# A change to a kernel

A Trainium2 kernel in raw Bass. Each change is traced through the code before it is run; then its result is given, and at the end why.

## The inputs

From the reference program:

~~~python
kernel_name = 'mk_xattn_ffn_d1_seqx_r4_42dba7'
~~~

The reference program's inputs, by name, type and shape:

~~~text
x: float32 [4, 512, 512]
ctx_2048: float32 [4, 512, 512]
L0_xattn_q_w: float32 [512, 2048]
L0_xattn_q_b: float32 [2048]
L0_xattn_k_w: float32 [512, 2048]
L0_xattn_k_b: float32 [2048]
L0_xattn_v_w: float32 [512, 2048]
L0_xattn_v_b: float32 [2048]
L0_xattn_ki_w: float32 [512, 2048]
L0_xattn_ki_b: float32 [2048]
L0_xattn_vi_w: float32 [512, 2048]
L0_xattn_vi_b: float32 [2048]
L0_xattn_o_w: float32 [2048, 512]
L0_xattn_o_b: float32 [512]
L0_xattn_nq_s: float32 [2048]
L0_xattn_nkt_s: float32 [2048]
L0_xattn_nki_s: float32 [2048]
L0_ffn_w1: float32 [1408, 512]
L0_ffn_w2: float32 [512, 1408]
L0_ffn_w3: float32 [1408, 512]
~~~

## The kernel

This version passes the check below. Parts that the changes do not touch are left out, as marked.

~~~python
from contextlib import ExitStack
import concourse.bass as bass
from concourse import mybir
ALU = mybir.AluOpType
ACT = mybir.ActivationFunctionType
F32 = mybir.dt.float32
F16 = mybir.dt.float16
BF16 = mybir.dt.bfloat16
U32 = mybir.dt.uint32
AX = mybir.AxisListType
RMAX = bass.bass_isa.ReduceOp.max
RADD = bass.bass_isa.ReduceOp.add
P = 128
NB, S, D = 4, 512, 512
H, DH = 16, 128
INNER = H * DH
N_IMG = 257
NT = S // P
# ... lines 19 to 25 left out
NU = H * NT
EPS_RMS, EPS_LN, EPS_Q = 1e-6, 1e-5, 1e-5
SX = 1024.0
SP_ = 4096.0
# ... lines 30 to 35 left out
GROUPS = ((0, N_IMG), (N_IMG, S))
def build(nc, x, ctx_in, q_w, q_b, k_w, k_b, v_w, v_b, ki_w, ki_b, vi_w, vi_b, o_w, o_b,
          nq_s, nkt_s, nki_s, w1, w2, w3, out):
    ctx = ExitStack()
    with ctx:
        def sb(name, shape, dt):
            return ctx.enter_context(nc.sbuf_tensor(name, shape, dt))
# ... lines 43 to 50 left out
        qt = sb("qt", [P, 2, H, S], F16)
        kt = sb("kt", [P, 2, H, S], F16)
        vt = sb("vt", [P, 2, NT, INNER], F16)
        ws = sb("ws", [P, 4, 2, NK, 512], F16)
        xc = sb("xc", [P, 2, 2, NK, S], F16)
        xt = xc[:, 0]
        ct = xc[:, 1]
        buf = sb("buf", [P, 8, 512], F32)
        bufa = buf[:, 0:4, :]
        bufb = buf[:, 4:8, :]
        pt = sb("pt", [P, 2, 2 * NT, S], F16)
        wide = sb("wide", [P, 4, 512], F32)
        p16 = wide[:, :, :].bitcast(F16)
        rtmp = wide[:, 1:4, :]
        cl_rows = wide[0:NB, 0, :]
        xres = sb("xres", [P, NT, D], F32)
        acc_q = sb("acc_q", [P, 512], F32)
        vrow = acc_q[0:NB, :]
        acc_k = sb("acc_k", [P, 512], F32)
        rob = sb("rob", [P, 2, 512], F32)
        rkb = rob[:, 0, :]
        obb = rob[:, 1, :]
        junk = rob[:, :, :].bitcast(BF16)
        ob_row = sb("ob_row", [1, 512], F32)
        ident = sb("ident", [P, P], F32)
        ones = sb("ones", [P, P], F32)
        identb = sb("identb", [P, P], BF16)
        unmagic = sb("unmagic", [P, 1], F32)
        magic = sb("magic", [P, 1], F32)
        par_rows = buf[:, 7, 0:P]
        par = sb("par", [P, 8, H], F32)
        bvo = sb("bvo", [P, H], F32)
        clf = sb("clf", [P, NK * NB], F32)
        clt = sb("clt", [P, 2, NK * NB], F16)
        csc = sb("csc", [P, 2], F32)
        csv = sb("csv", [P, NC], F32)
        stat = sb("stat", [P, 28], F32)
        astat = sb("astat", [P, 28], F32)
        fb = sb("fb", [P, 28], F32)
        uw = sb("uw", [P, 28], F32)
        sw = sb("sw", [P, 28], F32)
        wmx = sb("wmx", [P, 4], F32)
        mx = sb("mx", [P, 24], F32)
        amx = sb("amx", [P, 24], F32)
        msc = sb("msc", [P, 3], F32)
        isc = sb("isc", [P, 3], F32)
        pfn = sb("pfn", [P, 3], F32)
        sc = sb("sc", [P, 24], F32)
        gsc = sb("gsc", [P, 5], F32)
        nuw = sb("nuw", [P, 3, H], F32)
        nb = sb("nb", [P, 3, H], F32)
        sqs = sb("sqs", [P, 3, NC], F32)
        svs = sb("svs", [P, NC, 2], F32)
        sos = sb("sos", [P, 2, 2], F32)
        avec = sb("avec", [P, 3, H], F32)
        bvec = sb("bvec", [P, 3, H], F32)
        bvs = sb("bvs", [P, 2, H], F16)
        bsc = sb("bsc", [P, 2], F32)
        bso = sb("bso", [P, 2, 2], F32)
        lnst = sb("lnst", [P, NT, 6], F32)
        lnag = sb("lnag", [P, NT, 2], F32)
        lnr = sb("lnr", [P, 4, NT], F32)
        rest = sb("rest", [P, NT, 6], F32)
        lnm = sb("lnm", [P, TILES, 2], F32)
        lnf = sb("lnf", [P, 5, TILES], F32)
        rq = sb("rq", [P, 4, NT], F32)
        fmx = sb("fmx", [P, 6], F32)
        ffac = sb("ffac", [P, 3, TILES], F32)
        fhs = sb("fhs", [P, 2], F32)
        smax = sb("smax", [P, 8, 2], F32)
# ... lines 121 to 126 stand in the diff
        vt_flat = vt[:, :, :, :].rearrange("p a t n -> p (a t n)")
        vt_raw = vt_flat.bitcast(F32)
        pt_flat = pt[:, :, :, :].rearrange("p a t s -> p (a t s)")
        UNIT = [halves(vt_raw[:, j * 2048:(j + 1) * 2048]) for j in range(4)]
        UNIT.append(halves(xres[:, :, :].rearrange("p t n -> p (t n)")))
        UNIT.append(halves(wide[:, :, :].rearrange("p t n -> p (t n)")))
        def head_unit(buf_, c):
            return buf_[:, :, c * HC:(c + 1) * HC, :].bitcast(F32).rearrange("p a h s -> p a (h s)")
        c_rows = [vt_raw[:, 0:2048].rearrange("p (t n) -> p t n", t=NT),
                  vt_raw[:, 6144:8192].rearrange("p (t n) -> p t n", t=NT)]
        def c_raw(b):
            return c_rows[min(b, 1)]
        x_kt = head_unit(kt, 0).rearrange("p a (t n) -> p a t n", t=2)
        def x_tile(b, t):
            return x_kt[:, t // 2, t % 2, :] if b else c_rows[1][:, t, :]
        def x_loaded(b):
            return 16 + 32 * b
        f_raw = vt_raw[:, 0:NK * F]
        f_tern = pt_flat.bitcast(BF16)[:, 0:NK * F]
        f_turned = vt_flat.bitcast(BF16)[:, 0:NK * F]
        fw = kt[:, :, :, :].rearrange("p a h s -> p (a h s)").bitcast(BF16)
        xall = vt_raw.rearrange("p (t n) -> p t n", t=TILES)
        qf = qt[:, :, :, :].rearrange("p a h s -> p (a h s)")
        fo = [0]
        def carve(cols, dt):
            n = cols * (2 if dt == F32 else 1)
            v = qf[:, fo[0]:fo[0] + n].bitcast(dt)
            fo[0] += n
            return v
        x_first = xc[:, 0].rearrange("p a k n -> p (a k n)").bitcast(F32).rearrange("p (t n) -> p t n", t=NT)
        w1t = fw[:, 0:NK * F]
        w2t = ws[:, :, :, :, :].rearrange("p s a k n -> p (s a k n)").bitcast(BF16)[:, 0:NK * F]
        w3t = fw[:, NK * F:2 * NK * F]
        f_x = buf[:, 0, :]
        f_xr = buf[:, 1, :]
        f_xq = buf[:, 2, 0:256].bitcast(BF16)
        f_xqt = buf[:, 2, 256:512].bitcast(BF16)
        f_sg = carve(F, F32)
        f_h = carve(F, F32)
        f_h2 = carve(F, F32)
        f_hq = carve(F, BF16)
        f_hqt = carve(F, BF16)
        f_y = carve(512, F32)
        f_d = wide[:, 0, :]
        psum = pb("psum", [P, 8, 512])
        bank = [psum[:, i, :] for i in range(8)]
        c_bank = [bank[5], bank[6], bank[7], bank[4]]
        def x_bank(b, k):
            return bank[k % 3] if b else c_bank[k]
        s_const = sem("constants_made")
        s_identb = sem("bf16_identity_made")
        s_rawl = [sem(f"raw_chunk_loaded_in_unit{i}") for i in range(6)]
        s_qraw = [sem(f"q_w_chunk{c}_loaded") for c in range(NC)]
        s_kraw = [sem(f"k_w_chunk{c}_loaded") for c in range(NC)]
        s_par = sem("parameter_rows_loaded")
        s_clr = sem("last_image_keys_loaded")
        s_part = sem("parameters_transposed")
        s_parc = sem("parameters_kept")
        s_pmx = sem("parameter_maxima_made")
        s_pamx = sem("parameter_maxima_reduced")
        s_clm = sem("last_image_keys_maximum_made")
        s_obl = sem("o_bias_loaded")
        s_obm = sem("o_bias_multiplied")
        s_obr = sem("o_bias_row_summed")
# ... lines 191 to 238 left out
        s_exp = sem("exponentials_made")
        s_rec = sem("sums_inverted")
        s_srp = sem("inverted_sums_scaled")
        s_phi = sem("probabilities_of_image_high_made")
        s_pht = sem("probabilities_of_text_high_made")
# ... lines 244 to 356 left out
        LAG_MAX, LAG_REC, LAG_LOW = 1, 2, 4
# ... lines 358 to 413 left out
        def _(sp):
# ... lines 415 to 533 left out
                sp.wait_ge(s_ssq, 2 * b + 1)
                load_row(b, 0)
                sp.wait_ge(s_qk, 32 * b + 32)
                load(WV, 1)
                load(WVI, 1)
            def load_row(b, c):
                if b == 1 and c == 0:
                    sp.wait_ge(s_vls, 16 * NC)
                sp.wait_ge(s_rlo, 4 * b + c)
                sp.dma_start(vrow[0:1, :], v_last[b:b + 1, c * 512:(c + 1) * 512]).then_inc(s_vll, 16)
            def store_rows(c):
                sp.wait_ge(s_vle, c + 1)
                sp.dma_start(v_last[:, c * 512:(c + 1) * 512], vrow).then_inc(s_vls, 16)
            def row(b, c):
                if b == 0:
                    store_rows(c)
                elif c:
                    load_row(b, c)
            def core(b):
                for u in range(NU):
                    n = NU * b + u
                    if u == 0:
                        row(b, 0)
                    if u == 1:
                        row(b, 1)
                    if u == 7:
                        row(b, 2)
                    if u == 15:
                        row(b, 3)
                    if u == 36 and b < NB - 1:
                        sp.wait_ge(s_smm, NU * b + 16)
                        load_x_raw(b + 1)
                    h, i = u // NT, u % NT
                    if i == 0:
                        wait(sp, s_pv, H * b + h - 1)
                    sp.wait_ge(s_plo, n + 1)
                    sp.dma_start_transpose(pt[:, h % 2, :, i * P:(i + 1) * P], p16[:, n % 4, :])\
                      .then_inc(s_pt[n % 8], 16)
            for b in range(NB):
                if b == 0:
                    first_head()
                else:
                    head(b)
                core(b)
            xall_b = xall.rearrange("p (b t) n -> p b t n", b=NB)
            x_mid_b = x_mid.rearrange("b p t n -> p b t n")
            sp.dma_start(x_first, x_mid_b[:, 0]).then_inc(s_xfirst, 16)
            sp.wait_ge(s_raw, NB * NU)
            sp.dma_start(w1t, ffn_t[0, :, :]).then_inc(s_fw[0], 16)
            sp.dma_start(w3t, ffn_t[1, :, :]).then_inc(s_fw[1], 16)
            sp.wait_ge(s_op, 16 * NB - 8)
            sp.dma_start(w2t, ffn_t[2, :, :]).then_inc(s_fw[2], 16)
            sp.wait_ge(s_pv, NB * H)
            sp.dma_start(xall_b[:, 0], x_mid_b[:, 0]).then_inc(s_xall[0], 16)
            sp.dma_start(xall_b[:, 1:NB - 1], x_mid_b[:, 1:NB - 1]).then_inc(s_xall[1], 16)
            sp.wait_ge(s_lnm, 8 * NB)
            sp.dma_start(xall_b[:, NB - 1], xres[:, :, :]).then_inc(s_xall[2], 16)
            with sp.Fori(0, TILES) as t:
                rwait(sp, s_fy, t + 1 + CR1)
                sp.dma_start(out_view[bass.ds(t, 1)].rearrange("t p n -> (t p) n"), f_y).then_inc(s_fout, 16)
            sp.wait_ge(s_fout, 16 * TILES + 1)
        @block.gpsimd
        def _(pool):
            pool.memset(ident[:, :], 0.0).then_inc(s_const, 1)
# ... lines 598 to 603 stand in the diff
            pool.wait_ge(s_const, 3)
            pool.tensor_copy(identb[:, :], ident[:, :]).then_inc(s_identb, 1)
            for s, n in ((s_fout, CR1), (s_fxr, CR1), (s_fxq, CR1), (s_fy, CR1)):
                pool.sem_inc(s, n)
            def context_max(b):
                pool.wait_ge(s_cmx, b + 1)
                pool.partition_all_reduce(amx[:, 17:18], mx[:, 17:18], P, RMAX).then_inc(s_camx, 1)
            def statistics(c0, c1, op):
                pool.partition_all_reduce(astat[:, c0:c1], stat[:, c0:c1], P, op).then_inc(s_arq, 1)
            def qk_high(b, ph, j):
                n = 32 * b + 16 * ph + j
                pool.wait_ge(s_qkt, n + 1)
                if ph and j % 2:
                    pool.wait_ge(s_ktc, 8 * b + j // 2 + 1)
                pool.tensor_copy((qt, kt)[ph][:, 0, j, :], bufa[:, j % 4, :]).then_inc(s_qkh, 1)
            def add_bias(b):
                pool.wait_ge(s_xres, 16 * b + 16)
                for t in range(NT):
                    pool.tensor_tensor(xres[:, t, :], xres[:, t, :], obb, ALU.add).then_inc(s_xob, 1)
            def head(b):
                for j in range(H):
                    qk_high(b, 0, j)
                    if j == 2:
                        context_max(b)
                    if j == 5 and b:
                        pool.wait_ge(s_fsum, b)
                        pool.partition_all_reduce(amx[:, b - 1:b], mx[:, b - 1:b], P, RADD).then_inc(s_famx, 1)
                    if b == 0 and j == 7:
                        pool.wait_ge(s_dst, 4)
                        statistics(4, 8, RMAX)
                    if b == 0 and j == 11:
                        pool.wait_ge(s_dst, 8)
                        statistics(8, 12, RMAX)
                if b == 0:
                    pool.wait_ge(s_ast, 6)
                    statistics(20, 22, RADD)
                for j in range(H):
                    qk_high(b, 1, j)
                    if b == 0 and j == 7:
                        pool.wait_ge(s_ast, 8)
                        statistics(24, 26, RADD)
                    if b == 0 and j == 11:
                        pool.wait_ge(s_ast, 12)
                        statistics(12, 16, RADD)
                if b == 0:
                    pool.wait_ge(s_ast, 16)
                    statistics(16, 20, RADD)
                else:
                    add_bias(b)
            def core(b):
                for s in range(NU + LAG_REC):
                    u = s - LAG_MAX
                    if 0 <= u < NU:
                        n = NU * b + u
                        pool.wait_ge(s_raw, n + 1)
                        pool.tensor_scalar(snmax[:, n % 8, :], smax[:, n % 8, :], -1.0, None, ALU.mult)\
                            .then_inc(s_rdy, 1)
# ... lines 661 to 673 stand in the diff
                    add_bias(0)
            pool.wait_ge(s_ast, 4)
            statistics(0, 4, RADD)
            pool.wait_ge(s_pmx, 1)
            pool.partition_all_reduce(amx[:, 9:17], mx[:, 9:17], P, RMAX).then_inc(s_pamx, 1)
            pool.wait_ge(s_clm, 1)
            pool.partition_all_reduce(amx[:, 23:24], mx[:, 23:24], P, RMAX).then_inc(s_pamx, 1)
            for b in range(NB):
                head(b)
                core(b)
            def x_quant(t):
                rwait(pool, s_fa, (t + 1) * FA_PER)
                rwait(pool, s_fxq, t + CR1)
                pool.tensor_scalar(f_xr, f_x, fhs[:, 0:1], MAGIC, ALU.mult, ALU.add).then_inc(s_fxr, 1)
                rwait(pool, s_fxr, t * 2 + 1 + CR1)
                pool.tensor_scalar(f_xr, f_xr, MAGIC + 127.0, MAGIC - 128.0, ALU.min, ALU.max).then_inc(s_fxr, 1)
                rwait(pool, s_fxr, t * 2 + 2 + CR1)
                rwait(pool, s_fxe, t + CR1)
                pool.tensor_scalar(f_xq, f_xr, MAGIC, None, ALU.subtract).then_inc(s_fxq, 1)
            def final(t):
                rwait(pool, s_fyr, t + 1 + CR1)
                rwait(pool, s_fout, 16 * t + CR1)
                pool.tensor_tensor(f_y, f_d, xrow(t), ALU.add).then_inc(s_fy, 1)
            def body(t):
                if inside(t - 3):
                    final(t - 3)
                if inside(t + 2):
                    x_quant(t + 2)
            x_quant(0)
            x_quant(1)
            ffn_tiles(pool, body)
        @block.scalar
        def _(act):
            for s, n in ((s_fxe, CR1), (s_he, CR1), (s_hq, CR1), (s_fyr, CR1)):
                act.sem_inc(s, n)
            for v in range(8):
                act.dma_start(par_rows[v * H:(v + 1) * H, :],
# ... lines 711 to 717 stand in the diff
                col = STAT_COL[w, c]
                act.wait_ge(loaded, value)
                wait(act, s_ast, n_ast[0])
                act.activation(halves(junk.rearrange("p a n -> p (a n)")), chunk, ACT.Square, scale=2.0 ** -20,
                               accum_out=stat[:, col:col + 1]).then_inc(s_ast, 1)
                n_ast[0] += 1
            def split_high(n):
                w, c, t = SPLITS[n]
                chunk, loaded, value = source(w, c)
                act.wait_ge(loaded, value)
                act.wait_ge(s_sw, SW_OF[w, c])
                before = [e[2] for e in SPLITS[:n]].count(t)
                if before:
                    act.wait_ge(s_wst[t], 16 * before)
                if n in SPLIT_FREE:
                    act.wait_ge(s_qk, SPLIT_FREE[n])
                col = STAT_COL[w, c]
                act.activation(split_target(n, 0), chunk, ACT.Identity, scale=sw[:, col:col + 1]).then_inc(s_whi, 1)
            def x_high(b):
                for k in range(NK):
                    act.wait_ge(s_itr, b * 8 + k + 1)
                    act.activation(xt[:, 0, k, :], x_bank(b, k), ACT.Identity, scale=SX).then_inc(s_ihi, 1)
            def context_high(b):
                act.wait_ge(s_ccs, b + 1)
                for k in range(NK):
                    act.wait_ge(s_itr, b * 8 + 4 + k + 1)
                    act.activation(ct[:, 0, k, :], c_bank[k], ACT.Identity, scale=sc[:, 0:1]).then_inc(s_ihi, 1)
            def layernorm_root(b):
                act.wait_ge(s_lvar, b + 1)
                act.activation(lnr[:, 0, :], lnag[:, :, 1], ACT.Sqrt).then_inc(s_sql, 1)
            def q_tile(b, j):
                n, i, c = 32 * b + j, j % 4, j // HC
                act.wait_ge(s_qk, n + 1)
                wait(act, s_qkl, n - 3)
                act.activation(bufa[:, i, :], bank[i], ACT.Identity, scale=avec[:, 0, j:j + 1],
                               bias=bvec[:, 0, j:j + 1]).then_inc(s_qkt, 1)
                wait(act, s_acc, n - 3)
                act.activation(bufb[:, i, :], bank[i], ACT.Square, scale=sqs[:, 0, c:c + 1],
                               bias=par[:, V_QB, j:j + 1]).then_inc(s_qks, 1)
            def k_tile(b, j):
                n, i, c = 32 * b + 16 + j, j % 4, j // HC
                act.wait_ge(s_qk, n + 1)
                act.wait_ge(s_qkl, n - 3)
                if j % 2:
                    act.wait_ge(s_ktc, 8 * b + j // 2 + 1)
                    act.activation(bufa[:, i, 0:N_IMG], bank[i][:, 0:N_IMG], ACT.Identity,
                                   scale=avec[:, 2, j:j + 1], bias=bvec[:, 2, j:j + 1]).then_inc(s_qkt, 1)
                else:
                    act.activation(bufa[:, i, 0:N_IMG], bank[i][:, 0:N_IMG], ACT.Identity,
                                   scale=avec[:, 2, j:j + 1], bias=bvec[:, 2, j:j + 1])
                    act.activation(bufa[:, i, N_IMG:S], bank[i][:, N_IMG:S], ACT.Identity,
                                   scale=avec[:, 1, j:j + 1], bias=bvec[:, 1, j:j + 1]).then_inc(s_qkt, 1)
                act.wait_ge(s_acc, n - 3)
                act.activation(bufb[:, i, 0:N_IMG], bank[i][:, 0:N_IMG], ACT.Square,
                               scale=sqs[:, 2, c:c + 1], bias=par[:, V_KIB, j:j + 1])
                act.activation(bufb[:, i, N_IMG:S], bank[i][:, N_IMG:S], ACT.Square,
                               scale=sqs[:, 1, c:c + 1], bias=par[:, V_KB, j:j + 1]).then_inc(s_qks, 1)
            def head(b):
                if b == 0:
                    split_high(0)
                    split_high(1)
                    act.wait_ge(s_scq, 1)
                else:
                    act.wait_ge(s_plo, NU * b)
# ... lines 782 to 874 left out
            def core(b):
# ... lines 876 to 884 left out
                for s in range(N_SLOTS):
                    u = s - LAG_MAX
                    if 0 <= u < NU:
                        n = NU * b + u
                        act.wait_ge(s_rdy, n + 1)
                        for k, (c0, c1) in enumerate(GROUPS):
                            e = act.activation(buf[:, n % 8, c0:c1], buf[:, n % 8, c0:c1], ACT.Exp,
                                               bias=snmax[:, n % 8, k:k + 1], accum_out=ssum[:, n % 8, k:k + 1])
                        e.then_inc(s_exp, 1)
                    weights(b, s)
                    u = s - LAG_REC
                    if 0 <= u < NU:
                        n = NU * b + u
                        act.wait_ge(s_srp, n + 1)
                        if n >= 4:
                            act.wait_ge(s_pt[(n - 4) % 8], 16 * ((n - 4) // 8 + 1))
                        act.activation(p16[:, n % 4, 0:N_IMG], buf[:, n % 8, 0:N_IMG], ACT.Copy,
                                       scale=srp[:, n % 8, 0:1]).then_inc(s_phi, 1)
# ... lines 903 to 924 left out
            def ffn_start():
# ... lines 926 to 928 left out
                act.wait_ge(s_plo, NB * NU)
# ... lines 930 to 992 left out
        def _(dve):
# ... lines 994 to 1001 left out
            def layernorm_statistics(b):
# ... lines 1003 to 1009 left out
                dve.tensor_scalar(lnag[:, :, 1], lnag[:, :, 1], EPS_LN, None, ALU.add).then_inc(s_lvar, 1)
            def layernorm(b):
                dve.wait_ge(s_sql, b + 1)
                step(dve.reciprocal(lnr[:, 1, :], lnr[:, 0, :]))
                step(dve.tensor_tensor(lnr[:, 2, :], lnr[:, 1, :], lnr[:, 1, :], ALU.mult))
                step(dve.tensor_tensor(lnr[:, 2, :], lnr[:, 2, :], lnag[:, :, 1], ALU.mult))
                step(dve.tensor_scalar(lnr[:, 2, :], lnr[:, 2, :], -0.5, 1.5, ALU.mult, ALU.add))
# ... lines 1017 to 1029 left out
            def context_scale(b):
# ... lines 1031 to 1035 left out
                dve.reciprocal(sc[:, 0:1], sc[:, 9:10]).then_inc(s_ccs, 1)
# ... lines 1037 to 1049 left out
            def weight_scales(k, c0, c1, squares):
# ... lines 1051 to 1060 left out
                dve.reciprocal(sw[:, c0:c1], u).then_inc(s_sw, 1)
# ... lines 1062 to 1070 left out
            def q_scales():
# ... lines 1072 to 1075 left out
                step(dve.tensor_scalar(sc[:, 12:13], wmx[:, 0:1], ROOT_D, B(V_QB), ALU.mult, ALU.add))
# ... lines 1077 to 1079 left out
                step(dve.reciprocal(gsc[:, 0:1], sc[:, 12:13]))
# ... lines 1081 to 1099 left out
            def k_scales(b):
# ... lines 1101 to 1103 left out
                step(dve.tensor_scalar(sc[:, 13:14], wmx[:, 1:2], sc[:, 19:20], B(V_KB), ALU.mult, ALU.add))
                step(dve.tensor_scalar(sc[:, 14:15], wmx[:, 2:3], sc[:, 19:20], B(V_KIB), ALU.mult, ALU.add))
# ... lines 1106 to 1109 left out
                step(dve.reciprocal(gsc[:, 1:3], sc[:, 13:15]))
# ... lines 1111 to 1116 left out
            def v_scales(b):
                step(dve.tensor_scalar(sc[:, 15:16], wmx[:, 3:4], amx[:, 18:19], ROOT_D, ALU.mult, ALU.mult))
                step(dve.tensor_scalar(sc[:, 20:21], sc[:, 15:16], 2.0, B(V_VB), ALU.mult, ALU.add))
                step(dve.tensor_scalar(sc[:, 16:17], sc[:, 20:21], B(V_VIB), None, ALU.add))
# ... lines 1121 to 1123 left out
                step(dve.reciprocal(gsc[:, 3:5], sc[:, 15:17]))
                for t in range(2):
                    step(dve.tensor_scalar(svs[:, :, t], uwg[:, :, t], gsc[:, 3:4], sc[:, 9:10], ALU.mult, ALU.mult))
                step(dve.tensor_scalar(sc[:, 7:8], sc[:, 15:16], gsc[:, 4:5], 1.0 / SP_, ALU.mult, ALU.mult))
                dve.tensor_scalar(sos[:, :, :], uwg[:, 0:2, 2:4], sc[:, 16:17], None, ALU.mult).then_inc(s_scv, 1)
                dve.wait_ge(s_scv, b + 1)
            def v_constants():
                step(dve.tensor_reduce(wmx[:, 3:4], fbg[:, :, 0:2], AX.XY, ALU.max))
                step(dve.tensor_scalar(bsc[:, 0:1], amx[:, 12:13], amx[:, 13:14], TINY, ALU.add, ALU.max))
# ... lines 1133 to 1135 left out
                step(dve.reciprocal(bsc[:, 1:2], bsc[:, 0:1]))
# ... lines 1137 to 1145 left out
                step(dve.reciprocal(csc[:, 1:2], csc[:, 0:1]))
# ... lines 1147 to 1158 left out
            def ternary_scale(b):
# ... lines 1160 to 1162 left out
                dve.reciprocal(isc[:, w:w + 1], msc[:, w:w + 1]).then_inc(s_fsc, 1)
            def ternary(b):
                dve.wait_ge(s_frnd, b)
                dve.tensor_scalar(f_tern, f_raw, -MAGIC, 1.0, ALU.add, ALU.min).then_inc(s_tern, 1)
                dve.wait_ge(s_tern, 2 * b - 1)
                dve.tensor_scalar(f_tern, f_tern, -1.0, None, ALU.max).then_inc(s_tern, 1)
            def qk_low(b, ph, j):
# ... lines 1170 to 1175 left out
                dve.tensor_tensor(acc[:, :], acc[:, :], bufb[:, i, :], ALU.add).then_inc(s_acc, 1)
            def text_keys(b, j):
# ... lines 1178 to 1180 left out
                dve.tensor_scalar(bufa[:, i, N_IMG:S], bank[i][:, N_IMG:S], avec[:, 1, j:j + 1], bvec[:, 1, j:j + 1],
                                  ALU.mult, ALU.add).then_inc(s_ktc, 1)
            def q_norm_sum(b):
                dve.wait_ge(s_ssq, 2 * b + 1)
                dve.tensor_scalar(rq[:, 0, :], bank[4][:, 0:NT], 1.0 / INNER, EPS_RMS, ALU.mult, ALU.add)\
                   .then_inc(s_ssr, 1)
            def q_norm(b):
                dve.wait_ge(s_sqn, 2 * b + 1)
                step(dve.reciprocal(rq[:, 2, :], rq[:, 1, :]))
                step(dve.tensor_tensor(rq[:, 3, :], rq[:, 2, :], rq[:, 2, :], ALU.mult))
                step(dve.tensor_tensor(rq[:, 3, :], rq[:, 3, :], rq[:, 0, :], ALU.mult))
                step(dve.tensor_scalar(rq[:, 3, :], rq[:, 3, :], -0.5, 1.5, ALU.mult, ALU.add))
                step(dve.tensor_tensor(rq[:, 2, :], rq[:, 3, :], rq[:, 2, :], ALU.mult))
                step(dve.tensor_scalar(rq[:, 2, :], rq[:, 2, :], sc[:, 12:13], float(DH) ** -0.5, ALU.mult, ALU.mult))
            def k_norm(b):
                dve.wait_ge(s_ssq, 2 * b + 2)
                dve.tensor_scalar(rtmp[:, 0, :], bank[4], 1.0 / INNER, EPS_RMS, ALU.mult, ALU.add).then_inc(s_ssr, 1)
                dve.wait_ge(s_sqn, 2 * b + 2)
                step(dve.reciprocal(rkb, rtmp[:, 1, :]))
                step(dve.tensor_tensor(rtmp[:, 2, :], rkb, rkb, ALU.mult))
                step(dve.tensor_tensor(rtmp[:, 2, :], rtmp[:, 2, :], rtmp[:, 0, :], ALU.mult))
                step(dve.tensor_scalar(rtmp[:, 2, :], rtmp[:, 2, :], -0.5, 1.5, ALU.mult, ALU.add))
# ... lines 1203 to 1263 left out
                            v_constants()
                            v_scales(0)
                        for n in AFTER_K[c]:
                            split_low(n)
                k_norm(b)
            def v_low(b, c, i):
                n = 16 * b + 4 * c + i
                dve.wait_ge(s_vhi, n + 1)
                cs = svs[:, c, 0:1] if i in (2, 3) else svs[:, c, 1:2]
                high, low = (vt[:, a, i, c * 512:(c + 1) * 512] for a in range(2))
                dve.scalar_tensor_tensor(out=low, in0=job_bank(b, ("v", c, i)), scalar=cs, in1=high, op0=ALU.mult,
                                         op1=ALU.subtract).then_inc(s_vlo, 1)
            def row_low(b, c):
                dve.wait_ge(s_rhi, 4 * b + c + 1)
                dve.wait_ge(s_vlo, 16 * b + 4 * c + 3)
                high, low = (vt[0:1, a, 2, c * 512:(c + 1) * 512] for a in range(2))
                dve.scalar_tensor_tensor(out=low, in0=vrow[0:1, :], scalar=gsc[0:1, 3:4], in1=high, op0=ALU.mult,
                                         op1=ALU.subtract).then_inc(s_rlo, 1)
            def bias_row(b, g):
                dve.wait_ge(s_obl, 16)
                dve.wait_ge(s_obm, g + 1)
                wait(dve, s_obr, g)
                dve.scalar_tensor_tensor(out=ob_row[0:1, :], in0=job_bank(b, ("r", g, 0))[0:1, :],
                                         scalar=bso[0:1, g // 2, g % 2:g % 2 + 1], in1=ob_row[0:1, :], op0=ALU.mult,
                                         op1=ALU.add).then_inc(s_obr, 1)
            def bias_spread(b):
                dve.wait_ge(s_obm, NC + 1)
                dve.tensor_copy(obb, job_bank(b, ("s", 0, 0))).then_inc(s_obb, 1)
            def output_part(b, g, i):
                n = 16 * b + 4 * g + i
                dve.wait_ge(s_op, n + 1)
                if b == 0 and g < NC - 1:
                    dve.wait_ge(s_xres, 16)
                else:
                    dve.wait_ge(s_xob, 4 * b + 4)
                if g:
                    dve.wait_ge(s_res, n - 3)
                dve.scalar_tensor_tensor(out=xres[:, i, :], in0=job_bank(b, ("o", g, i)),
                                         scalar=sos[:, g // 2, g % 2:g % 2 + 1], in1=xres[:, i, :], op0=ALU.mult,
                                         op1=ALU.add).then_inc(s_res, 1)
            def job_read(b, job):
                for kind, g, _ in whole_before(b, job):
                    if kind == "r":
                        bias_row(b, g)
                    if kind == "s":
                        bias_spread(b)
                kind, c, i = job
                if kind == "v":
                    v_low(b, c, i)
                    if i == NT - 1:
                        row_low(b, c)
                else:
                    output_part(b, c, i)
            def core(b):
                for job in JOBS[1][:EARLY_JOBS]:
                    job_read(b, job)
                for s in range(N_SLOTS):
                    u = s - LAG_MAX
                    if 0 <= u < NU:
                        n = NU * b + u
                        dve.wait_ge(s_smm, n + 1)
                        wait(dve, s_plo, n - 7)
                        for k, (c0, c1) in enumerate(GROUPS):
                            ins = dve.tensor_tensor_reduce(out=buf[:, n % 8, c0:c1], in0=bank[n % 3][:, c0:c1],
                                                           in1=rkb[:, c0:c1], scale=rq[:, 2, u % NT:u % NT + 1],
                                                           scalar=-3.0e38, op0=ALU.mult, op1=ALU.max,
                                                           accum_out=smax[:, n % 8, k:k + 1])
                        ins.then_inc(s_raw, 1)
# ... lines 1332 to 1339 stand in the diff
                        dve.wait_ge(s_phi, n + 1)
                        dve.wait_ge(s_pht, n + 1)
                        for k, (c0, c1) in enumerate(GROUPS):
                            ins = dve.scalar_tensor_tensor(out=p16[:, n % 4, S + c0:S + c1], in0=buf[:, n % 8, c0:c1],
                                                           scalar=srp[:, n % 8, k:k + 1], in1=p16[:, n % 4, c0:c1],
                                                           op0=ALU.mult, op1=ALU.subtract)
                        ins.then_inc(s_plo, 1)
                    for job in ended_in(s - 1):
                        job_read(b, job)
                    if s >= LAG_OLOW and (s - LAG_OLOW) % NT == 0:
                        h = (s - LAG_OLOW) // NT
                        if h < H:
                            dve.wait_ge(s_ohi, H * b + h + 1)
                            dve.scalar_tensor_tensor(out=qt[:, 1, h, :], in0=bank[3 + h % 2], scalar=sc[:, 7:8],
                                                     in1=qt[:, 0, h, :], op0=ALU.mult, op1=ALU.subtract)\
                               .then_inc(s_olo, 1)
                    if b < NB - 1 and s == STATS_SLOT:
                        layernorm_statistics(b + 1)
                        dve.wait_ge(s_rlo, 4 * b + 4)
                        step(dve.memset(acc_q[:, :], 0.0))
                    if b < NB - 1 and s == XN_SLOT:
                        layernorm(b + 1)
                    if b == NB - 1 and s == FFN_SLOT + 1:
                        ffn_start()
                for i in range(NT):
                    job_read(b, ("o", NC - 1, i))
                    if b < NB - 1 and i == 1:
                        x_low(b + 1, (0, 1, 2))
                    if b < NB - 1 and i == 2:
                        x_low(b + 1, (3,))
            nf = [0]
            def lf(ins):
                nf[0] += 1
                ins.then_inc(s_lnf, 1)
                dve.wait_ge(s_lnf, nf[0])
            def layernorm_factors(part):
                f = [lnf[:, k, LN_PARTS[part]] for k in range(5)]
                mean, var = lnm[:, LN_PARTS[part], 0], lnm[:, LN_PARTS[part], 1]
                dve.wait_ge(s_lnm, 8 * (NB - 1 + part))
                lf(dve.tensor_scalar(f[0], var, EPS_LN, None, ALU.add))
                dve.wait_ge(s_fsq, 1 + part)
                lf(dve.reciprocal(f[2], f[1]))
                lf(dve.tensor_tensor(f[3], f[2], f[2], ALU.mult))
                lf(dve.tensor_tensor(f[3], f[3], f[0], ALU.mult))
                lf(dve.tensor_scalar(f[3], f[3], -0.5, 1.5, ALU.mult, ALU.add))
                lf(dve.tensor_tensor(f[1], f[3], f[2], ALU.mult))
                lf(dve.scalar_tensor_tensor(out=f[4], in0=mean, scalar=-1.0, in1=f[1], op0=ALU.mult, op1=ALU.mult))
                assert nf[0] == LNF_STEPS * (part + 1)
            def ffn_start():
                layernorm_factors(0)
                for t in range(2):
                    x_max(t)
                    x_step(t)
                    x_scales(t)
            def x_max(t):
                rwait(dve, s_fxn, t + 1)
                dve.tensor_reduce(fmx[:, 0:1], f_x, AX.X, ALU.max, apply_absolute_value=True).then_inc(s_fa, 1)
            def x_step(t):
                rwait(dve, s_fa, t * FA_PER + 1)
                dve.tensor_scalar(fmx[:, 1:2], fmx[:, 0:1], EPS_Q, 1.0 / 127.0, ALU.max, ALU.mult).then_inc(s_fa, 1)
            def x_scales(t):
                rwait(dve, s_fa, t * FA_PER + 2)
                dve.reciprocal(fhs[:, 0:1], fmx[:, 1:2]).then_inc(s_fa, 1)
                dve.tensor_scalar(ffac[:, 0:2, bass.ds(t, 1)].rearrange("p a b -> p (a b)"), msc[:, 0:2], fmx[:, 1:2],
                                  None, ALU.mult).then_inc(s_fa, 1)
# ... lines 1405 to 1407 left out
                rwait(dve, s_hr, 2 * t + CR1)
                dve.scalar_tensor_tensor(out=f_h[:, c0:c0 + n], in0=bank[2 + 2 * (f % 2)][:, 0:n],
                                         scalar=ffac[:, 1, bass.ds(t, 1)], in1=f_sg[:, c0:c0 + n],
                                         op0=ALU.mult, op1=ALU.mult).then_inc(s_h, 1)
            def hidden_max(t, f):
                c0, n = FCH[f]
                rwait(dve, s_h, t * 3 + f + 1 + CR3)
                dve.tensor_reduce(fmx[:, 2 + f:3 + f], f_h[:, c0:c0 + n], AX.X, ALU.max,
                                  apply_absolute_value=True).then_inc(s_fc, 1)
            def h_scale(t):
                m = [3]
                def go(ins, hold=True):
                    m[0] += 1
                    ins.then_inc(s_fc, 1)
                    if hold:
                        rwait(dve, s_fc, t * FC_PER + m[0])
                rwait(dve, s_fc, t * FC_PER + 3)
                go(dve.tensor_scalar(fmx[:, 5:6], fmx[:, 2:3], fmx[:, 3:4], fmx[:, 4:5], ALU.max, ALU.max))
                go(dve.tensor_scalar(fmx[:, 5:6], fmx[:, 5:6], EPS_Q, 1.0 / 127.0, ALU.max, ALU.mult))
                go(dve.tensor_scalar(ffac[:, 2, bass.ds(t, 1)], msc[:, 2:3], fmx[:, 5:6], None, ALU.mult), False)
                go(dve.reciprocal(fhs[:, 1:2], fmx[:, 5:6]))
                assert m[0] == FC_PER, m[0]
                rwait(dve, s_hq, t + CR1)
                dve.tensor_scalar(f_h2, f_h, fhs[:, 1:2], MAGIC, ALU.mult, ALU.add).then_inc(s_hr, 1)
                rwait(dve, s_hr, 2 * t + 1 + CR1)
                dve.tensor_scalar(f_h2, f_h2, MAGIC + 127.0, MAGIC - 128.0, ALU.min, ALU.max).then_inc(s_hr, 1)
            dve.wait_ge(s_part, 1)
            step(dve.tensor_copy(par[:, :, :], bank[0][:, 0:P].rearrange("p (v h) -> p v h", v=8)))
            dve.tensor_copy(clf[:, :], bank[1][:, 0:NK * NB]).then_inc(s_parc, 1)
            dve.wait_ge(s_parc, 1)
            dve.tensor_reduce(mx[:, 23:24], clf[:, :], AX.X, ALU.max, apply_absolute_value=True).then_inc(s_clm, 1)
            dve.tensor_reduce(mx[:, 9:17], par[:, :, :], AX.X, ALU.max, apply_absolute_value=True).then_inc(s_pmx, 1)
            step(dve.tensor_tensor(bvo[:, :], par[:, V_VB, :], par[:, V_VIB, :], ALU.add))
            step(dve.memset(acc_q[:, :], 0.0))
            step(dve.memset(acc_k[:, :], 0.0))
            layernorm_statistics(0)
            layernorm(0)
            weight_scales(1, 0, 4, True)
            q_scales()
            x_low(0)
            for b in range(NB):
                head(b)
                core(b)
            def body(t):
                if inside(t):
                    hidden(t, 0)
                if inside(t + 2):
                    x_max(t + 2)
                if inside(t):
                    hidden_max(t, 0)
                if inside(t + 2):
                    x_step(t + 2)
                if inside(t):
                    hidden(t, 1)
                if inside(t + 2):
                    x_scales(t + 2)
                if inside(t):
                    hidden_max(t, 1)
                    hidden(t, 2)
                    hidden_max(t, 2)
                    h_scale(t)
                if t_is(t, 0):
                    residual_statistics(NB - 1)
                    layernorm_factors(1)
            ffn_tiles(dve, body)
# ... lines 1473 to 1479 stand in the diff
                pe.transpose(bank[1][:, k * NB:(k + 1) * NB], cl_rows[:, k * P:(k + 1) * P], ident[0:NB, 0:NB])
            pe.transpose(bank[0][:, 0:P], par_rows, ident[:, :]).then_inc(s_part, 1)
            def triple(dst, lh, ll, rh, rl, first, last):
                pe.matmul(dst, lh, rh, start=first, stop=False)
                pe.matmul(dst, lh, rl, start=False, stop=False)
                return pe.matmul(dst, ll, rh, start=False, stop=last)
            def project(dst, lhs, rhs, ks=range(NK)):
                for k in ks:
                    mm = triple(dst, lhs(0, k), lhs(1, k), rhs(0, k), rhs(1, k), k == 0, k == NK - 1)
                return mm
            def transpose_x(b, ks=range(NK)):
                pe.wait_ge(s_xn, 4 * b + 4)
                for k in ks:
                    if b and k == 3:
                        pe.wait_ge(s_ilo, 8 * b + 1)
                    for t in range(NT):
                        mm = pe.transpose(x_bank(b, k)[:, t * P:(t + 1) * P], x_tile(b, t)[:, k * P:(k + 1) * P],
                                          ident[:, :])
                    mm.then_inc(s_itr, 1)
            def transpose_context(b):
                pe.wait_ge(s_cin, 16 * b + 16)
                pe.wait_ge(s_ilo, 8 * b + 4)
                wait(pe, s_res, 16 * b)
                for k in range(NK):
                    for t in range(NT):
                        mm = pe.transpose(c_bank[k][:, t * P:(t + 1) * P], c_raw(b)[:, t, k * P:(k + 1) * P],
                                          ident[:, :])
                    mm.then_inc(s_itr, 1)
            def head(b):
                pe.wait_ge(s_ilo, 8 * b + 4)
                if b == 0:
                    pe.wait_ge(s_parc, 1)
                wait(pe, s_raw, NU * b)
                wait(pe, s_olo, H * b)
                for j in range(H):
                    c, i = j // HC, j % HC
                    w = weight_ready(pe, b, WQ, c)
                    wait(pe, s_qks, 32 * b + j - 3)
                    project(bank[i], lambda a, k: w[:, a, k, i * P:(i + 1) * P], lambda a, k: xt[:, a, k, :])\
                        .then_inc(s_qk, 1)
                    if j == 9:
                        transpose_context(b)
                pe.wait_ge(s_ilo, 8 * b + 8)
                for j in range(H):
                    c, i = j // HC, j % HC
                    w = weight_ready(pe, b, WK, c)
                    wi = weight_ready(pe, b, WKI, c)
                    pe.wait_ge(s_qks, 32 * b + 16 + j - 3)
                    if j >= 4 and j % 2:
                        pe.wait_ge(s_ktc, 8 * b + (j - 4) // 2 + 1)
                    project(bank[i][:, 0:N_IMG], lambda a, k: wi[:, a, k, i * P:(i + 1) * P],
                            lambda a, k: ct[:, a, k, 0:N_IMG])
                    project(bank[i][:, N_IMG:S], lambda a, k: w[:, a, k, i * P:(i + 1) * P],
                            lambda a, k: ct[:, a, k, N_IMG:S]).then_inc(s_qk, 1)
                    if j == 5:
                        pe.wait_ge(s_acc, 32 * b + 16)
                        for t in range(NT):
                            mm = pe.matmul(bank[4][:, t:t + 1], acc_q[:, t * P:(t + 1) * P], ones[:, 0:1],
                                           start=True, stop=True)
                        mm.then_inc(s_ssq, 1)
            def k_norm_sum(b):
                pe.wait_ge(s_acc, 32 * b + 32)
                pe.wait_ge(s_ssr, 2 * b + 1)
                pe.matmul(bank[4], ones[:, :], acc_k[:, :], start=True, stop=True).then_inc(s_ssq, 1)
# ... lines 1544 to 1608 left out
            def core(b):
# ... lines 1610 to 1614 left out
                for s in range(N_SLOTS):
                    if s < NU:
                        n, h, i = NU * b + s, s // NT, s % NT
# ... lines 1618 to 1624 left out
                    if s >= LAG_PV and (s - LAG_PV) % NT < 2 and (s - LAG_PV) // NT < H:
                        h, part = (s - LAG_PV) // NT, (s - LAG_PV) % NT
                        if part == 0:
                            for i in range(NT):
                                n = NU * b + h * NT + i
# ... lines 1630 to 1644 left out
                for i in range(NT):
                    half_job(b, ("o", NC - 1, i), 0)
                    half_job(b, ("o", NC - 1, i), 1)
                    if b < NB - 1 and i == 1:
                        wait(pe, s_raw, NU * (b + 1))
# ... lines 1650 to 1705 left out
_OUTS = [((NB, S, D), 'float32')]
# ... lines 1707 to 1723 left out
~~~

## The check

Each version is built for the chip and then run in the instruction-level simulator with its race detector on. The run must end, and the outputs must be finite and agree with the reference within bounds. A version can fail by a data race, a semaphore race, a deadlock, NaN or inf, wrong values, a read of memory that it has not written, or a refusal by the build. The simulator fills memory that was never written with NaN and refuses most reads of bytes that still belong to an earlier tile.

## Change 1, to the kernel above

~~~diff
--- before.py
+++ after.py
@@ -121,6 +121,7 @@
         snmax = sb("snmax", [P, 8, 2], F32)
         ssum = sb("ssum", [P, 8, 2], F32)
         srec = sb("srec", [P, 8, 2], F32)
+        spc = sb("spc", [P, 2], F32)
         srp = sb("srp", [P, 8, 2], F32)
         def halves(ap):
             return ap.rearrange("p (a n) -> p a n", a=2)
@@ -598,6 +599,7 @@
             pool.memset(ones[:, :], 1.0).then_inc(s_const, 1)
             pool.memset(unmagic[:, :], -MAGIC).then_inc(s_identb, 1)
             pool.memset(magic[:, :], MAGIC).then_inc(s_identb, 1)
+            pool.memset(spc[:, :], SP_).then_inc(s_identb, 1)
             pool.wait_ge(s_const, 2)
             pool.affine_select(out=ident[:, :], in_=ident[:, :], compare_op=ALU.not_equal, fill=1.0, base=0,
                                pattern=[[-1, P]], channel_multiplier=1).then_inc(s_const, 1)
@@ -661,13 +663,15 @@
                     u = s - LAG_REC
                     if 0 <= u < NU:
                         n = NU * b + u
-                        pool.wait_ge(s_rec, n + 1)
-                        pool.tensor_scalar(srp[:, n % 8, :], srec[:, n % 8, :], SP_, 0.0, ALU.mult, ALU.add)\
+                        pool.wait_ge(s_exp, n + 1)
+                        pool.wait_ge(s_identb, 4)
+                        pool.tensor_tensor(srp[:, n % 8, :], spc[:, :], ssum[:, n % 8, :], ALU.divide)\
                             .then_inc(s_srp, 1)
+                        pool.wait_ge(s_srp, n + 1)
                         if n >= 4:
                             pool.wait_ge(s_pt[(n - 4) % 8], 16 * ((n - 4) // 8 + 1))
-                        pool.tensor_scalar(p16[:, n % 4, N_IMG:S], buf[:, n % 8, N_IMG:S], srec[:, n % 8, 1:2], SP_,
-                                           ALU.mult, ALU.mult).then_inc(s_pht, 1)
+                        pool.tensor_scalar(p16[:, n % 4, N_IMG:S], buf[:, n % 8, N_IMG:S], srp[:, n % 8, 1:2], None,
+                                           ALU.mult).then_inc(s_pht, 1)
                 if b == 0:
                     pool.wait_ge(s_obb, 1)
                     pool.wait_ge(s_res, 12)
@@ -711,7 +715,7 @@
                               par_dram[v].rearrange("(h d) -> h d", h=H)).then_inc(s_par, 16)
             act.dma_start(cl_rows, ctx_in[:, N_IMG - 1, :]).then_inc(s_clr, 16)
             act.dma_start(ob_row[0:1, :], o_b.rearrange("(a n) -> a n", a=1)).then_inc(s_obl, 16)
-            act.wait_ge(s_identb, 3)
+            act.wait_ge(s_identb, 4)
             n_ast = [0]
             def square_sum(w, c):
                 chunk, loaded, value = source(w, c)
@@ -1332,8 +1336,7 @@
                     u = s - LAG_REC
                     if 0 <= u < NU:
                         n = NU * b + u
-                        dve.wait_ge(s_exp, n + 1)
-                        dve.reciprocal(srec[:, n % 8, :], ssum[:, n % 8, :]).then_inc(s_rec, 1)
+                        pass
                     u = s - LAG_LOW
                     if 0 <= u < NU:
                         n = NU * b + u
@@ -1473,7 +1476,7 @@
         @block.tensor
         def _(pe):
             pe.wait_ge(s_const, 3)
-            pe.wait_ge(s_identb, 3)
+            pe.wait_ge(s_identb, 4)
             pe.wait_ge(s_par, 16 * 8)
             pe.wait_ge(s_clr, 16)
             for k in range(NK):
~~~

### Trace

1. The hunks, in order.
 - Hunk 1 allocates `spc`, [P, 2] F32, 8 bytes per partition.
 - Hunk 2 adds a GpSimd memset of `spc` to `SP_` and a fourth increment of `s_identb`.
 - Hunk 3, GpSimd `core`: the wait on `s_rec` becomes waits on `s_exp` and `s_identb` 4. `srp` becomes `spc / ssum`. A self-wait on `s_srp` is added. The text-half `tensor_scalar` takes `srp[:, n % 8, 1:2]` alone.
 - Hunk 4, ScalarE: the `s_identb` wait goes from 3 to 4.
 - Hunk 5, VectorE: the `s_exp` wait, the reciprocal into `srec` and the `s_rec` increment go.
 - Hunk 6, TensorE: the `s_identb` wait goes from 3 to 4.

2. Space. Large tensors, in bytes: `qt`, `kt`, `vt`, `ws` at 32768 each make 131072. `xc`, `buf`, `pt` at 16384 each bring 180224. `wide` and `xres` bring 196608. `acc_q`, `acc_k`, `rob`, `ob_row` add 10240, giving 206848. `ident`, `ones`, `identb` add 1280, giving 208128. The printed small tensors come to about 3950 (with TILES = 16 and NK = NC = 4), so about 212080 against about 208 KiB. Rounding each small tensor to 32 bytes would add about 370 more. Some 380 bytes stay free, and `spc` needs 8, or 32 if rounded. Lines 43 to 50 are left out and could hold a tensor, so the margin is thin but the printed sum fits.

3. `s_identb`. Its increments are `unmagic`, `magic`, `spc`, and `tensor_copy(identb...)` after `pool.wait_ge(s_const, 3)`: total 4. Does a waiter at 4 need all of them? Yes, 4 is the full count, so no subset can meet it. The printed ScalarE and TensorE waits both moved to 4. A leftover wait at 3 could be met without `identb` having been finished, but none is printed; left-out lines are not judged. GpSimd's own wait at 4 follows all four in program order, so it cannot block.

4. First read of `spc`. The memset covers both columns on 128 partitions. The first division, n = 0, comes after `pool.wait_ge(s_identb, 4)`, which closes the write-to-read order even between Q7 cores.

5. Operands of the division. `srp[:, n % 8, :]`, `spc[:, :]` and `ssum[:, n % 8, :]` are all SBUF, F32, [128, 2]. GpSimd has no PSUM operand here. The order gives in0 / in1 = 4096 / sum, the intended value. The Trainium skill lists `tensor_tensor` on GPSIMD but does not say which ALU operations it takes, so `ALU.divide` stays a residual risk with no line against it. The second instruction, `tensor_scalar(..., srp[:, n % 8, 1:2], None, ALU.mult)`, has the form of the `snmax` instruction, with a [P, 1] F32 pointer scalar on all 128 partitions.

6. Reads of `ssum`. For n = 0, ScalarE runs two Exp instructions with `accum_out=ssum[:, 0, k:k + 1]`, and `e.then_inc(s_exp, 1)` sits on the second. The queue is strict FIFO, so the first precedes it. GpSimd waits for `s_exp` 1. For n = 100 it waits for 101, slot 4; for n = 255 it waits for 256, slot 7. The same wait covers `buf[:, n % 8, N_IMG:S]`, which previously was covered through `s_rec`.

7. Is `ssum` overwritten too early? Exp of unit 108 rewrites slot 4 after `s_rdy` 109. GpSimd increments that at loop step 109, while the division of 100 was at step 102 and was followed by `pool.wait_ge(s_srp, 101)`. The read is complete. The removed VectorE read needs no protection any longer.

8. `srp` within GpSimd. The division of n increments `s_srp` to n + 1, then `pool.wait_ge(s_srp, n + 1)` stands before the scalar read. Only this instruction increments the semaphore, once a unit. ScalarE still waits for `s_srp` n + 1 before `scale=srp[:, n % 8, 0:1]`.

9. Overwriting `srp`: the removed `s_rec` wait also ordered GpSimd behind VectorE. Can division 108 hit slot 4 while VectorE's low part of 100 still reads it? Exp 108 requires `s_rdy` 109, which requires `s_raw` 109, and VectorE issues raw 108 only after `wait(dve, s_plo, n - 7)`, that is 101. So low part 100 has finished. It waited for `s_phi` 101, so ScalarE's read of that slot has finished too. The chain survives without `s_rec`. For n below 8 no earlier user of the slot exists. At a batch start, n = 64 follows the same arithmetic with `s_plo` 57.

10. VectorE after losing `s_exp`. Its low part reads `buf`, `srp` and `p16`. It waits for `s_phi` n + 1, issued by ScalarE behind the Exps and behind `s_srp`, and for `s_pht` n + 1, issued by GpSimd after its self-wait. Both writes of `buf`, `srp` column 0 and column 1 are covered. Its write of `smax` slot n % 8 has the `s_plo` n - 7 chain, which includes the earlier `snmax` and Exp. The next write into `buf` has that wait too.

11. `p16`. GpSimd keeps `pool.wait_ge(s_pt[(n - 4) % 8], ...)`; for n = 4 that is `s_pt[0]` at 16, for n = 12 `s_pt[0]` at 32. The transpose of n - 4 has then read its row, and the low part of n - 4 preceded it through `s_plo`.

12. Does a cycle arise? At GpSimd step s, `snmax` of s - 1 goes first, then the wait for Exp s - 2. Exp s - 2 needs `s_rdy` s - 1, already given at the preceding step. ScalarE at step s issues Exp s - 1 before it waits for `s_srp` of s - 2, and its `s_rdy` comes before GpSimd's division. VectorE loses a wait and gains none. The last unit, u = 63, has its division at s = 65, inside `range(NU + LAG_REC)`, which ends at 65 only if it runs 66 steps; 64 + 2 = 66, so it does.

13. `pass` leaves the VectorE branch valid. `s_rec` and `srec` have no printed user left; left-out ones are not judged.

14. Values. High becomes fp16(buf · srp) and low is buf · srp minus high, from the same `srp`, so both halves match in scale. The sum of exponentials is at least 1 in a group with its own maximum, so no zero divisor appears. The change is at most one rounding in fp32.

15. Forecast: no race, cycle or unwritten read follows from the printed code. The riskiest new access is the write of `srp` slot n % 8 without `s_rec`, closed by `wait(dve, s_plo, n - 7)` ahead of `s_raw`. What remains is the legality of the divide on GpSimd and the thin space. A pass is expected.

Verdict before the run: it passes the check (chance of passing: 80 in 100).

### Result

The version was refused by the build.

~~~text
AssertionError: tensor_tensor on nc.gpsimd: divide with in0 dt.float32, in1 dt.float32 and out dt.float32 has no Pool-engine datapath: with a floating-point out the Pool engine runs only pow, or add, subtract and mult on floating-point inputs (neuron-cc: NCC_IBIR766 "the Pool engine only supports pow/add/subtract/mult for float TensorTensor", or NCC_IXCG966 / NCC_IXCG083 when in0 is a 32- or 64-bit integer); use nc.vector.tensor_tensor
  line 1724, in kernel: build(nc, *args)
  line 596, in build: @block.gpsimd
  line 687, in _: core(b)
  line 668, in core: pool.tensor_tensor(srp[:, n % 8, :], spc[:, :], ssum[:, n % 8, :], ALU.divide)\
~~~

## Why change 1 failed

Another version passed the same check. Against the failing version:

~~~diff
--- before.py
+++ after.py
@@ -121,7 +121,7 @@
         snmax = sb("snmax", [P, 8, 2], F32)
         ssum = sb("ssum", [P, 8, 2], F32)
         srec = sb("srec", [P, 8, 2], F32)
-        spc = sb("spc", [P, 2], F32)
+        minus = sb("minus", [P, 2], F32)
         srp = sb("srp", [P, 8, 2], F32)
         def halves(ap):
             return ap.rearrange("p (a n) -> p a n", a=2)
@@ -599,7 +599,7 @@
             pool.memset(ones[:, :], 1.0).then_inc(s_const, 1)
             pool.memset(unmagic[:, :], -MAGIC).then_inc(s_identb, 1)
             pool.memset(magic[:, :], MAGIC).then_inc(s_identb, 1)
-            pool.memset(spc[:, :], SP_).then_inc(s_identb, 1)
+            pool.memset(minus[:, :], -1.0).then_inc(s_identb, 1)
             pool.wait_ge(s_const, 2)
             pool.affine_select(out=ident[:, :], in_=ident[:, :], compare_op=ALU.not_equal, fill=1.0, base=0,
                                pattern=[[-1, P]], channel_multiplier=1).then_inc(s_const, 1)
@@ -665,13 +665,15 @@
                         n = NU * b + u
                         pool.wait_ge(s_exp, n + 1)
                         pool.wait_ge(s_identb, 4)
-                        pool.tensor_tensor(srp[:, n % 8, :], spc[:, :], ssum[:, n % 8, :], ALU.divide)\
+                        pool.tensor_tensor(srec[:, n % 8, :], ssum[:, n % 8, :], minus[:, :], ALU.pow)\
+                            .then_inc(s_rec, 1)
+                        pool.wait_ge(s_rec, n + 1)
+                        pool.tensor_scalar(srp[:, n % 8, :], srec[:, n % 8, :], SP_, 0.0, ALU.mult, ALU.add)\
                             .then_inc(s_srp, 1)
-                        pool.wait_ge(s_srp, n + 1)
                         if n >= 4:
                             pool.wait_ge(s_pt[(n - 4) % 8], 16 * ((n - 4) // 8 + 1))
-                        pool.tensor_scalar(p16[:, n % 4, N_IMG:S], buf[:, n % 8, N_IMG:S], srp[:, n % 8, 1:2], None,
-                                           ALU.mult).then_inc(s_pht, 1)
+                        pool.tensor_scalar(p16[:, n % 4, N_IMG:S], buf[:, n % 8, N_IMG:S], srec[:, n % 8, 1:2], SP_,
+                                           ALU.mult, ALU.mult).then_inc(s_pht, 1)
                 if b == 0:
                     pool.wait_ge(s_obb, 1)
                     pool.wait_ge(s_res, 12)
@@ -1333,10 +1335,6 @@
                                                            scalar=-3.0e38, op0=ALU.mult, op1=ALU.max,
                                                            accum_out=smax[:, n % 8, k:k + 1])
                         ins.then_inc(s_raw, 1)
-                    u = s - LAG_REC
-                    if 0 <= u < NU:
-                        n = NU * b + u
-                        pass
                     u = s - LAG_LOW
                     if 0 <= u < NU:
                         n = NU * b + u
~~~

GpSimd's new instruction is `pool.tensor_tensor(srp[:, n % 8, :], spc[:, :], ssum[:, n % 8, :], ALU.divide)`. All three tensors are declared F32. The builder's rule, stated by the message, is that with a floating-point output the Pool engine runs only pow, or add, subtract and mult on floating-point inputs. Divide is outside that list, so the assertion fires when `core(b)` first emits this line, for batch 0 and unit 0. No semaphore value or order of events plays a part. The rule comes from the message; the Trainium skill's GPSIMD page shows a `tensor_tensor` add and gives no list of float operations.

The repair fills `minus` with -1.0 and issues `ALU.pow` with `ssum` as base, which gives 1 / sum in `srec` through an operation the message names as allowed. It then waits for `s_rec` at n + 1 and forms `srp` by a multiplication with `SP_`. That is a cure, since the illegal operation is gone and the intended reciprocal stays on GpSimd. In the first kernel the reciprocal was `dve.reciprocal(srec[:, n % 8, :], ssum[:, n % 8, :])` on VectorE, so GpSimd never divided.

On a chip. The build refuses this version, so no program exists and nothing reaches a chip.

The trace in hindsight. Step 5 went wrong. It checked memory, dtype and shape, then left `ALU.divide` as "a residual risk with no line against it", and step 15 forecast a pass with that operation unsettled. Placement of operands was taken to carry legality of the operation. The printed code gave a warning, though not the rule: the printed float GpSimd `tensor_tensor` calls, in `add_bias` and `final`, use only `ALU.add`, and the original reciprocal stood on VectorE. The list of allowed operations is the builder's.

Step 7 also numbers steps wrongly. The loop runs 66 steps per batch, so no step 109 or 102 exists. Unit n = 100 has u = 36 and is divided at s = 38; n = 108 has u = 44 and its `snmax` comes at s = 45. The order claimed still holds. The space sum of step 2, recounted, stands.

To carry over. When arithmetic moves from VectorE to GpSimd, check the ALU operation together with the output dtype against what the Pool engine accepts: for a float `tensor_tensor` the message allows pow, add, subtract and mult, and not divide.
